# A change to a kernel

A Trainium2 kernel in raw Bass. Each change is traced through the code before it is run; then its result is given, and at the end why.

## The inputs

The reference program's inputs, by name, type and shape:

~~~text
x: float32 [8, 100, 128]
ctx_1024: float32 [8, 1444, 128]
L0_xattn_enc_in_w: float32 [384, 128]
L0_xattn_enc_in_b: float32 [384]
L0_xattn_enc_out_w: float32 [128, 128]
L0_xattn_enc_out_b: float32 [128]
L0_xattn_enc_ff1_w: float32 [512, 128]
L0_xattn_enc_ff1_b: float32 [512]
L0_xattn_enc_ff2_w: float32 [128, 512]
L0_xattn_enc_ff2_b: float32 [128]
L0_xattn_enc_n1_s: float32 [128]
L0_xattn_enc_n1_b: float32 [128]
L0_xattn_enc_n2_s: float32 [128]
L0_xattn_enc_n2_b: float32 [128]
L0_xattn_enc_rel: float32 [256, 16]
L0_xattn_dec_sa_in_w: float32 [384, 128]
L0_xattn_dec_sa_in_b: float32 [384]
L0_xattn_dec_sa_out_w: float32 [128, 128]
L0_xattn_dec_sa_out_b: float32 [128]
L0_xattn_dec_ca_in_w: float32 [384, 128]
L0_xattn_dec_ca_in_b: float32 [384]
L0_xattn_dec_ca_out_w: float32 [128, 128]
L0_xattn_dec_ca_out_b: float32 [128]
L0_xattn_dec_ff1_w: float32 [512, 128]
L0_xattn_dec_ff1_b: float32 [512]
L0_xattn_dec_ff2_w: float32 [128, 512]
L0_xattn_dec_ff2_b: float32 [128]
L0_xattn_dec_n1_s: float32 [128]
L0_xattn_dec_n1_b: float32 [128]
L0_xattn_dec_n2_s: float32 [128]
L0_xattn_dec_n2_b: float32 [128]
L0_xattn_dec_n3_s: float32 [128]
L0_xattn_dec_n3_b: float32 [128]
L0_xattn_dec_rel_self: float32 [256, 16]
L0_xattn_dec_rel_cross: float32 [256, 16]
L1_xattn_in_proj_w: float32 [384, 128]
L1_xattn_in_proj_b: float32 [384]
L1_xattn_out_w: float32 [128, 128]
L1_xattn_out_b: float32 [128]
L1_xattn_score_w: float32 [1, 128]
L1_xattn_score_b: float32 [1]
~~~

## The kernel

This version passes the check below. Parts that the changes do not touch are left out, as marked.

~~~python
import concourse.bass as bass
from concourse import mybir
from contextlib import ExitStack
B, T, Q, D, H, HD = 8, 1444, 100, 128, 16, 8
TOPK = 10
KT, NT = 121, 12
LAST = T - KT * (NT - 1)
CH, NC = 4 * KT, 3
CW = [CH, CH, T - 2 * CH]
QC, NQ = T // 4, 4
MD = 128
HALO = MD - 2
NPROD = 9 * HD
NSTEP = 3 * NT
ROWS = NPROD + NSTEP + 3
SUB = 32
BW = SUB + 2 * HALO
# ... lines 18 to 37 left out
GLEN = SW + KT - 1
RLEN = BW + SUB
G0 = STRIP0 + KT - 1
DTS = dict(fp32=mybir.dt.float32, bf16=mybir.dt.bfloat16, fp32r=mybir.dt.float32r)
class Mem:
    pass
def hinted_loop(nc, eng, start, end):
    return nc.Fori(start, end, engines=[eng.engine], hint_back_edge=True)
def setup_phase(nc, m):
    fp32, bf16 = DTS["fp32"], DTS["bf16"]
    ALU, ACT = mybir.AluOpType, mybir.ActivationFunctionType
    ctx = ExitStack()
    with ctx:
        sb = lambda name, shape, dt: ctx.enter_context(nc.sbuf_tensor(name, shape, dt))
        sem = lambda name: nc.alloc_semaphore(name)
        band = sb("band", [128, H, BW], fp32)
        rest = sb("rest", [128, H, BW], fp32)
        piece = [sb(f"band_piece{s}", [128, H, BW], bf16) for s in range(3)]
        left = sb("left", [128, H], fp32)
# ... lines 57 to 138 left out
    ctx = ExitStack()
    with ctx:
        sb = lambda name, shape, dt: ctx.enter_context(nc.sbuf_tensor(name, shape, dt))
        x = sb("x", [128, NC, CH], fp32)
        xc = sb("xc", [128, NC, CH], fp32)
        sq = sb("sq", [128, NC, CH], fp32)
        sd = sb("sd", [128, NC, CH], fp32)
# ... lines 146 to 216 left out
            def load(b):
                for c in range(NC):
                    n, w = b * NC + c, CW[c]
                    pool.wait_ge(centred, slot_free(n))
                    pool.dma_start(x[:, c, 0:w], m.inputs["ctx"][b, :, CH * c:CH * c + w]).then_inc(x_in[c], 16)
# ... lines 222 to 329 left out
SLOTS = 4
# ... lines 331 to 344 left out
def wait_alone(eng, signal, value, passed):
    eng.wait_ge(signal, value)
    eng.sem_inc(passed, 1)
def rows_of(t):
    return KT if t < NT - 1 else LAST
def strips_of(rows):
    return [(SUB * i, min(SUB, rows - SUB * i)) for i in range(4)]
def attention_phase(nc, m):
    fp32, bf16 = DTS["fp32"], DTS["bf16"]
    ALU, ACT, AX = mybir.AluOpType, mybir.ActivationFunctionType, mybir.AxisListType
    ctx = ExitStack()
    with ctx:
        sb = lambda name, shape, dt: ctx.enter_context(nc.sbuf_tensor(name, shape, dt))
        sem = lambda name: nc.alloc_semaphore(name)
        queries = [sb(f"queries{j}", [ROWS, KT * NT], bf16) for j in range(SLOTS)]
        keys = [sb(f"keys{j}", [ROWS, T], bf16) for j in range(SLOTS)]
# ... lines 361 to 363 left out
        ident3 = sb("ident3", [3 * SUB, SUB], bf16)
# ... lines 365 to 368 left out
        shift = sb("shift", [KT, NT], fp32)
        shift_rest = sb("shift_rest", [KT, NT], fp32)
        pieces = sb("pieces", [128, 3, 32], bf16)
# ... lines 372 to 377 left out
        loaded = [sem(f"a_loaded{j}") for j in range(SLOTS)]
# ... lines 379 to 383 left out
        scored = sem("a_scored")
        maxed = sem("a_maxed")
        lowered = sem("a_lowered")
        split_step = sem("a_split_step")
# ... lines 388 to 391 left out
        exp_out = sem("a_exp_out")
        multiplied = sem("a_multiplied")
        unit_done = sem("a_unit_done")
        copied = sem("a_copied")
        passed = {e: sem(f"a_passed_{e}") for e in ("pool", "sp", "dve")}
# ... lines 397 to 421 left out
            def load(u, h, b, j):
                wait_alone(pool, unit_done, u + 1, passed["pool"])
                first = h * HD
                for s in range(3):
                    src = m.d_qp[b, s:s + 1, bass.ds(first, HD), :].to_broadcast([3, HD, T])
                    pool.dma_start(queries[j][24 * s:24 * s + 24, 0:T], src).then_inc(loaded[j], 16)
                    pool.dma_start(keys[j][24 * s:24 * s + 24, :], m.d_kp[b, :, bass.ds(first, HD), :]).then_inc(loaded[j], 16)
                pool.dma_start(keys[j][NPROD:NPROD + NSTEP, :], m.d_step[bass.ds(h, 1), :, :].rearrange("o r t -> (o r) t")).then_inc(loaded[j], 16)
                pool.dma_start(band[j][:, :, :], m.d_band[bass.ds(h, 1), :, :, :].rearrange("o r i w -> (o r) i w")).then_inc(loaded[j], 16)
                pool.dma_start(v_in[j][:, :], m.d_v[b, bass.ds(h, 1), :, :].rearrange("o p x -> (o p) x")).then_inc(loaded[j], 16)
# ... lines 432 to 517 left out
            def maximum(u, j, i, ns):
                for n in ns:
                    t, half = n // NH, n % NH
                    rows = rows_of(t)
                    x0 = HALF * half - KT * t + STRIP0
                    wait_alone(dve, scored, u * NA + n + 1, passed["dve"])
                    block_ps = a_ps[0:rows, 2 * half:2 * half + 2, 0:KC]
                    nc.vector.tensor_tensor_reduce(
                        out=block_ps, in0=block_ps, in1=strip[i][0:rows, x0:x0 + HALF].rearrange("p (c x) -> p c x", c=2), scale=1.0, scalar=-3e38,
                        op0=ALU.add, op1=ALU.max, accum_out=tops[j % 2][0:rows, t, half:half + 1]).then_inc(maxed, 1)
# ... lines 528 to 631 left out
        def _(act):
# ... lines 633 to 636 left out
            def exponentiate(u, ts):
                for t in ts:
                    rows = rows_of(t)
# ... lines 640 to 648 left out
            def unit(u, i):
# ... lines 650 to 658 left out
def context_phase(nc, m):
    fp32, bf16 = DTS["fp32"], DTS["bf16"]
    ALU, ACT = mybir.AluOpType, mybir.ActivationFunctionType
    ctx = ExitStack()
    with ctx:
        sb = lambda name, shape, dt: ctx.enter_context(nc.sbuf_tensor(name, shape, dt))
        sem = lambda name: nc.alloc_semaphore(name)
        den = sb("den", [B * H, T], fp32)
        x, att, inv, x1, xc, sq, sd, xn, kc, kl = (sb(f"c_{n}", [128, NC, CH], fp32) for n in ("x", "att", "inv", "x1", "xc", "sq", "sd", "xn", "kc", "kl"))
# ... lines 668 to 675 left out
        passed = sem("c_passed")
        loaded, x_loaded, kl_st, kc_st, vl_st, vc_st = ([sem(f"c_{n}{c}") for c in range(NC)] for n in ("loaded", "x_loaded", "kl_st", "kc_st", "vl_st", "vc_st"))
        block = ctx.enter_context(nc.Block())
        @block.sync
        def _(sp):
# ... lines 681 to 686 left out
            with hinted_loop(nc, sp, 0, B) as b:
# ... lines 688 to 692 left out
                for store, ready, src, dst in ((vl_st, vl_out, vl, m.d_vl), (vc_st, vc_out, vc, m.d_vc)):
                    for c in range(NC):
                        n = b * NC + c
                        sp.wait_ge(ready, done(n))
                        part = src[:, c, :, :, :].rearrange("p t g x -> p t (g x)") if src is vc else src[:, c, :, :]
# ... lines 698 to 725 left out
        def _(pe):
            for s in (proj, mean, var, f2_mm, kl_mm, kc_mm, vl_mm, vc_mm):
                pe.sem_inc(s, NC)
            def keys_values(b, chunks, src, k_name, v_name, ready, k_mm, v_mm, k_free, v_free):
                for c in chunks:
# ... lines 731 to 737 left out
                    for t in range(4):
                        rows = min(KT, w - KT * t)
# ... lines 740 to 778 left out
        def _(act):
# ... lines 780 to 782 left out
            def keys_values(b, chunks, k, v, k_name, k_mm, v_mm, k_out, v_out, k_st, v_st):
                for c in chunks:
# ... lines 785 to 790 left out
                    full = w // KT
# ... lines 792 to 818 left out
        def _(dve):
# ... lines 820 to 825 left out
            with hinted_loop(nc, dve, 0, B) as b:
# ... lines 827 to 837 left out
                for c in range(NC):
                    n, w = b * NC + c, CW[c]
                    dve.wait_ge(dev, done(n))
                    nc.vector.reciprocal(sd[:, c, 0:w], sd[:, c, 0:w]).then_inc(recip, 1)
                    dve.wait_ge(recip, done(n))
                    nc.vector.tensor_tensor(xc[:, c, 0:w], xc[:, c, 0:w], sd[:, c, 0:w], ALU.mult).then_inc(scaled, 1)
                for c in range(NC):
                    n, w = b * NC + c, CW[c]
                    dve.wait_ge(f2_mm, done(n))
                    nc.vector.scalar_tensor_tensor(out=x1[:, c, 0:w], in0=f2_ps[:, 0:w], scalar=m.column("e_b2"), in1=x1[:, c, 0:w], op0=ALU.add, op1=ALU.add).then_inc(mem, 1)
NB = 2
# ... lines 849 to 861 stand in the diff
                pe.wait_ge(src_ready, i + 1)
            self.nc.tensor.matmul(mean_ps[i][:, 0:HW], self.m.mean_w[:, :], src[:, i, :], start=True, stop=True).then_inc(self.mean, 1)
        for i in range(NB):
            pe.wait_ge(self.squared, i + 1)
            self.nc.tensor.matmul(var_ps[i][:, 0:HW], self.m.mean_w[:, :], self.sq[:, i, :], start=True, stop=True).then_inc(self.var, 1)
    def vector(self, dve, src, mean_ps):
        ALU = mybir.AluOpType
        for i in range(NB):
            dve.wait_ge(self.mean, i + 1)
            self.nc.vector.tensor_tensor(self.xc[:, i, :], src[:, i, :], mean_ps[i][:, 0:HW], ALU.subtract).then_inc(self.centred, 1)
        for i in range(NB):
            dve.wait_ge(self.dev, i + 1)
            self.nc.vector.reciprocal(self.sd[:, i, :], self.sd[:, i, :]).then_inc(self.recip, 1)
            dve.wait_ge(self.recip, i + 1)
            self.nc.vector.tensor_tensor(self.xc[:, i, :], self.xc[:, i, :], self.sd[:, i, :], ALU.mult).then_inc(self.scaled, 1)
    def gpsimd(self, pool):
        for i in range(NB):
            pool.wait_ge(self.centred, i + 1)
            self.nc.gpsimd.tensor_tensor(self.sq[:, i, :], self.xc[:, i, :], self.xc[:, i, :], mybir.AluOpType.mult).then_inc(self.squared, 1)
    def scalar(self, act, var_ps):
        ACT = mybir.ActivationFunctionType
        for i in range(NB):
            act.wait_ge(self.var, i + 1)
            self.nc.scalar.activation(self.sd[:, i, :], var_ps[i][:, 0:HW], ACT.Sqrt, bias=self.m.eps[:, 0:1]).then_inc(self.dev, 1)
        for i in range(NB):
            act.wait_ge(self.scaled, i + 1)
            self.nc.scalar.activation(self.out[:, i, :], self.xc[:, i, :], ACT.Identity, scale=self.m.column(self.scale), bias=self.m.column(self.shift)).then_inc(self.normed, 1)
def target_self_phase(nc, m):
    fp32 = DTS["fp32"]
    ALU, ACT, AX = mybir.AluOpType, mybir.ActivationFunctionType, mybir.AxisListType
    ctx = ExitStack()
    with ctx:
        sb = lambda name, shape: ctx.enter_context(nc.sbuf_tensor(f"s_{name}", shape, fp32))
        sem = lambda name: nc.alloc_semaphore(f"s_{name}")
# ... lines 896 to 902 stand in the diff
        top, total = sb("top", [Q, H]), sb("total", [Q, H])
# ... lines 904 to 910 stand in the diff
             "inverted", "turned_mm", "turned_out", "averaged", "scaled", "biased_o", "back", "att_out", "proj", "y_out", "cq_mm", "cq_out"))
        passed = {e: sem(f"passed_{e}") for e in ("pool", "dve", "act")}
        block = ctx.enter_context(nc.Block())
        mean_ps, var_ps = [bank[:, i, :] for i in (0, 1)], [bank[:, i, :] for i in (2, 3)]
        def in_pairs(eng, step):
            with hinted_loop(nc, eng, 0, B // 2 - 1) as pair:
# ... lines 917 to 920 left out
        @block.sync
        def _(sp):
            for i in range(NB):
# ... lines 924 to 929 stand in the diff
                pe.sem_inc(s, LEAD)
            pe.sem_inc(turned_mm, 2 * LEAD)
            pe.wait_ge(y_in, 32)
            n1.tensor(pe, m.y, None, mean_ps, var_ps)
            for i in range(NB):
                pe.wait_ge(n1.normed, i + 1)
                nc.tensor.matmul(bank[:, 4 + i, 0:HW], m.weight("s_q"), n1.out[:, i, :], start=True, stop=True).then_inc(q_mm, 1)
# ... lines 937 to 945 left out
            def scores(b, i):
                pe.wait_ge(gathered, b * 3 + 3 + LEAD)
                pe.wait_ge(biased_s, b * 4 + LEAD)
                for h in range(H):
                    last = nc.tensor.matmul(bank[0:Q, h // 4, Q * (h % 4):Q * (h % 4) + Q], qhs[i][:, h, :], kbs[i][:, :], start=True, stop=True)
                    if h % 4 == 3:
                        last.then_inc(scored, 1)
# ... lines 953 to 975 left out
            for i in range(NB):
                pe.wait_ge(n2.normed, i + 1)
                nc.tensor.matmul(bank[:, 6 + i, 0:HW], m.weight("c_q"), n2.out[:, i, :], start=True, stop=True).then_inc(cq_mm, 1)
        @block.gpsimd
        def _(pool):
            for s in (gathered,):
                pool.sem_inc(s, LEAD)
            n1.gpsimd(pool)
# ... lines 984 to 996 stand in the diff
            for s in (expd, turned_out):
                act.sem_inc(s, LEAD)
            n1.scalar(act, var_ps)
            for i in range(NB):
                act.wait_ge(k_mm, i + 1)
                nc.scalar.activation(k[:, 4 * i:4 * i + 4, :].rearrange("p b x -> p (b x)"), bank[:, 6 + i, 0:HW], ACT.Identity, bias=m.column("s_bk")).then_inc(k_out, 1)
# ... lines 1003 to 1016 left out
        def _(dve):
# ... lines 1018 to 1059 left out
            for i in range(NB):
                dve.wait_ge(cq_mm, i + 1)
                nc.vector.tensor_scalar(m.cq[:, 4 * i:4 * i + 4, :].rearrange("p b x -> p (b x)"), bank[:, 6 + i, 0:HW], m.column("c_bq"), SCALE, ALU.add, ALU.mult).then_inc(cq_out, 1)
XSLOTS = 3
PAIR = 2 * HD + 1
GROUPS = 4
GHEADS = H // GROUPS
X0, XC = 482, 481
TURNS = 2 * KT + Q - 1
# ... lines 1069 to 1111 stand in the diff
        def place_turn(v):
            return place(v + 1, 0, GROUPS if v + 1 < B else 0)
        def place_sums(b):
            return place(b + LAG, 0, GROUPS if b + LAG < B else 0) + (1 if b + LAG <= B else 0)
        @block.sync
        def _(sp):
            def load(b):
                if b >= XSLOTS:
                    sp.wait_ge(scored, 2 * NT * (b - XSLOTS + 1))
                sp.dma_start(keys[b % XSLOTS][:, :], m.d_kc[b, :, :]).then_inc(loaded[b % XSLOTS], 16)
            def load_values(b):
# ... lines 1123 to 1138 stand in the diff
            load(2)
            for b in range(XSLOTS, B):
                load(b)
                load_values(b - 1)
            load_values(B - 1)
            sp.wait_ge(sel_in, 16)
        @block.gpsimd
        def _(pool):
            def mask_queries(b):
                if b >= XSLOTS:
# ... lines 1149 to 1170 stand in the diff
            def next_bank(n):
                if n >= BANKS:
                    pe.wait_ge(emptied, n - BANKS + 1)
                return n % BANKS
            def maximum(v, t, groups):
                k, c = t // 3, t % 3
                if t == 0:
                    pe.wait_ge(loaded[v % XSLOTS], 16 * (v // XSLOTS + 1))
                    pe.wait_ge(masked, v + 1)
                lo, w = (0, X0) if c == 0 else (X0 + XC * (c - 1), XC)
                for g in groups:
                    bank = next_bank(place(v, t, g))
# ... lines 1183 to 1193 stand in the diff
                last.then_inc(full, 1)
            def specials(v):
                if v and v <= B:
                    turn(v - 1)
                if v >= LAG:
                    add_up(v - LAG)
            def scores(b, t, half):
                j, n, rows = b % XSLOTS, NT * b + t, rows_of(t)
                groups = range(2 * half, 2 * half + 2)
                if t == 0:
# ... lines 1204 to 1223 stand in the diff
                pe.wait_ge(exp_out, 2 * n + 2)
                if t == 0:
                    pe.wait_ge(v_loaded[b % 2], 16 * (b // 2 + 1))
                    if b:
                        pe.wait_ge(copied, b)
                for r in range(2):
                    for i in range(4):
                        p = 4 * r + i
# ... lines 1232 to 1241 stand in the diff
                ahead = n + AHEAD
# ... lines 1243 to 1264 stand in the diff
                    act.wait_ge(full, place_sums(b - 2) + 1)
                nc.scalar.activation(kept[b % 2][:, :], o_ps[:, 0:4 * Q], ACT.Copy).then_inc(copied, 1)
            for n in range(B * NT):
                rows = rows_of(n % NT)
                if n >= 2:
                    act.wait_ge(multiplied, n - 1)
                for i in range(2):
                    act.wait_ge(scored, 2 * n + i + 1)
                    nc.scalar.activation(probs[n % 2][0:rows, 2 * i:2 * i + 2, :], s_ps[0:rows, 2 * i:2 * i + 2, 0:GHEADS * Q], ACT.Exp).then_inc(exp_out, 1)
                if n % NT == 1 and n > NT:
                    copy_result(n // NT - 1)
            copy_result(B - 1)
        @block.vector
# ... lines 1278 to 1296 stand in the diff
                                                       op0=ALU.add, op1=ALU.max, accum_out=tops[v % 2][:, h, 0:1]).then_inc(emptied, 1)
# ... lines 1298 to 1319 stand in the diff
            def finish(b):
                n = place_sums(b)
                dve.wait_ge(full, n + 1)
                nc.vector.reciprocal(inv[:, :], m_ps[:, n % BANKS, Q:2 * Q]).then_inc(inverted, 1)
                dve.wait_ge(inverted, b + 1)
                nc.vector.tensor_tensor(product[:, :], m_ps[:, n % BANKS, 0:Q], inv[:, :], ALU.mult).then_inc(emptied, 1)
                dve.wait_ge(emptied, n + 1)
                att = m.att[:, :, :].rearrange("p i x -> p (i x)")[:, Q * b:Q * b + Q]
                nc.vector.tensor_scalar(att, product[:, :], m.column("c_bv"), None, ALU.add).then_inc(att_out, 1)
            for v in range(B + LAG):
                if v < B:
                    maximum(v, 0)
                if v and v <= B:
                    turn(v - 1)
                if v >= LAG:
                    finish(v - LAG)
                if v < B:
# ... lines 1337 to 1342 stand in the diff
    ctx = ExitStack()
    with ctx:
        sb = lambda name, shape: ctx.enter_context(nc.sbuf_tensor(f"f_{name}", shape, fp32))
        sem = lambda name: nc.alloc_semaphore(f"f_{name}")
        hid = sb("hid", [128, NB, 4, HW])
# ... lines 1348 to 1352 left out
        before, slots = sb("before", [Q, Q]), sb("slots", [Q, TOPK])
        picked, tq = sb("picked", [128, B * TOPK]), sb("tq", [128, B, TOPK])
        bank = ctx.enter_context(nc.psum_tensor("f_bank", [128, 8, 512], fp32))
# ... lines 1356 to 1455 left out
GR = GH * TOPK
def last_attention_phase(nc, m):
    fp32 = DTS["fp32"]
    ALU, ACT, AX = mybir.AluOpType, mybir.ActivationFunctionType, mybir.AxisListType
    ctx = ExitStack()
    with ctx:
        sb = lambda name, shape: ctx.enter_context(nc.sbuf_tensor(f"l_{name}", shape, fp32))
        sem = lambda name: nc.alloc_semaphore(f"l_{name}")
        keys = [sb(f"keys{i}", [128, T]) for i in range(2)]
# ... lines 1465 to 1467 left out
        top, total = sb("top", [GR, 2]), sb("total", [GR, 2])
# ... lines 1469 to 1473 left out
        s_ps = ctx.enter_context(nc.psum_tensor("l_s_ps", [128, NQ, 512], fp32))
# ... lines 1475 to 1477 left out
        (const_in, gathered, scored, topped, expd, turned_mm, turned_out, averaged, inverted, masked, folded, joined_s, proj, rows_s, placed, out_s, out_st) = (sem(n) for n in (
            "const_in", "gathered", "scored", "topped", "expd", "turned_mm", "turned_out", "averaged", "inverted", "masked", "folded", "joined_s", "proj", "rows_s", "placed", "out_s", "out_st"))
        loaded = [sem(f"loaded{i}") for i in range(2)]
        passed = {e: sem(f"passed_{e}") for e in ("pool", "sp", "act", "dve")}
        block = ctx.enter_context(nc.Block())
        def steps(pair, last=False):
# ... lines 1484 to 1510 left out
        def _(pe):
# ... lines 1512 to 1514 left out
            def scores(b, i, g):
                n = b * 2 + g
                if g == 0:
                    pe.wait_ge(loaded[i], (b - i) * 16 + 32)
                    pe.wait_ge(gathered, b + 1 + LEAD)
                pe.wait_ge(expd, n + LEAD)
                for c in range(NQ):
                    last = nc.tensor.matmul(s_ps[0:GR, c, 0:QC], qh[i][:, GH * g:GH * g + GH, :].rearrange("p h r -> p (h r)"), keys[i][:, QC * c:QC * c + QC], start=True, stop=True)
                last.then_inc(scored, 1)
            def turn(n):
                pe.wait_ge(expd, n + 1 + LEAD)
                pe.wait_ge(turned_out, n + LEAD)
                for t in range(NT):
                    rows = rows_of(t)
                    last = nc.tensor.transpose(t_ps[0:rows, t // 6, GR * (t % 6):GR * (t % 6) + GR], probs[:, :, :].rearrange("p c x -> p (c x)")[:, KT * t:KT * t + rows], m.ident[0:GR, 0:GR])
                last.then_inc(turned_mm, 1)
            def average(i, n):
                pe.wait_ge(turned_out, n + 1 + LEAD)
                pe.wait_ge(masked, n + LEAD)
                for t in range(NT):
                    rows = rows_of(t)
# ... lines 1536 to 1585 left out
        def _(dve):
# ... lines 1587 to 1589 left out
            def maximum(b, i, g):
                dve.wait_ge(scored, b * 2 + g + 1 + LEAD)
                nc.vector.tensor_reduce(top[:, g:g + 1], s_ps[0:GR, :, 0:QC], AX.XY, ALU.max, negate=True).then_inc(topped, 1)
            def batches(pair, last=False):
                for b, i, g, ahead in steps(pair, last):
# ... lines 1595 to 1603 left out
                    if g:
# ... lines 1605 to 1607 left out
                        nc.vector.tensor_tensor(rows_out[:, bass.ds(b, 1), :].rearrange("p o x -> p (o x)"), j_ps[0:TOPK, 128:128 + D], m.row("t_bo")[0:TOPK, :], ALU.add).then_inc(rows_s, 1)
            maximum(0, 0, 0)
            with hinted_loop(nc, dve, 0, B // 2 - 1) as pair:
                batches(pair)
            batches(B // 2 - 1, last=True)
            for b in range(B):
# ... lines 1614 to 1620 stand in the diff
    m.inputs = inputs
    m.out = out
    def dram(name, shape, dt):
        return nc.dram_tensor(name, shape, dt, kind="Internal").ap()
    m.d_qp = dram("d_qp", (B, 3, D, T), bf16)
    m.d_kp = dram("d_kp", (B, 3, D, T), bf16)
# ... lines 1627 to 1633 left out
    m.d_kl, m.d_kc = (dram(n, (B, D, T), fp32) for n in ("d_kl", "d_kc"))
# ... lines 1635 to 1637 left out
    ctx = ExitStack()
    with ctx:
        sb = lambda name, shape, dt: ctx.enter_context(nc.sbuf_tensor(name, shape, dt))
# ... lines 1641 to 1643 left out
        m.ident = sb("ident", [128, 128], fp32)
# ... lines 1645 to 1647 left out
        m.left = sb("left_bias", [128, H], fp32)
        m.right = sb("right_bias", [128, H], fp32)
        m.head_mask = sb("head_mask", [128, H], fp32)
        m.score_b = sb("score_b", [1, 1], fp32)
        m.y = sb("y", [128, NB, HW], fp32)
        m.att = sb("att", [128, NB, HW], fp32)
# ... lines 1654 to 1664 left out
def lay_out(x):
# ... lines 1666 to 1685 left out
    at = lambda p: np.where(p < 0, np.minimum(-p, MD - 1), np.minimum(p, MD - 1) + MD)
    rev = HALO + SUB - 1 - np.arange(RLEN)
    keys, part = np.arange(T), np.arange(128)
# ... lines 1689 to 1697 left out
    own = part[None, None, :] // HD == (8 * np.arange(2)[None, :, None] + group_row[:, None, None] // TOPK)
    cross_sel = np.zeros((128, 2, 4, 128), np.float32)
    for p in range(H // 2):
        for h in range(2):
            for d in range(HD):
                cross_sel[32 * (p % 4) + HD * h + d, 0, 2 * (p // 4) + h, HD * (2 * p + h) + d] = 1
# ... lines 1704 to 1710 stand in the diff
        "w": np.concatenate(w, 1), "vec": np.stack(vec, 1), "rowv": np.stack(rowv),
        "line": np.tile(g(e + "enc_rel")[at(pos)].T, (1, KT)), "rev": np.tile(g(e + "enc_rel")[at(rev)].T, (1, SUB)),
        "edge": np.stack([g(e + "enc_rel")[MD - 1], g(e + "enc_rel")[2 * MD - 1]]),
        "tile_ind": ind.astype(bf16), "q_steps": q_steps.astype(bf16),
        "ones3": np.ones((3, T), bf16), "ident3": np.tile(np.eye(SUB), (3, 1)).astype(bf16),
        "ident": np.eye(128, dtype=np.float32), "mean": np.full((128, 128), 1 / D, np.float32),
        "den_sel": (part[:, None] == part[None, :] // 32 * 32 + HD).astype(np.float32),
        "self_line": line("dec_rel_self", 2 * Q), "cross_line": line("dec_rel_cross", X0 + Q),
        "cross_turn": np.tile(g(e + "dec_rel_cross")[at(2 * KT - 1 - np.arange(TURNS))].T, (1, KT)),
# ... lines 1720 to 1724 left out
        "slots": np.tile(np.arange(TOPK, dtype=np.float32), (Q, 1)),
# ... lines 1726 to 1738 left out
~~~

## The check

Each version is built for the chip and then run in the instruction-level simulator with its race detector on. The run must end, and the outputs must be finite and agree with the reference within bounds. A version can fail by a data race, a semaphore race, a deadlock, NaN or inf, wrong values, a read of memory that it has not written, or a refusal by the build. The simulator fills memory that was never written with NaN and refuses most reads of bytes that still belong to an earlier tile.

## Change 1, to the kernel above

~~~diff
--- before.py
+++ after.py
@@ -849,13 +849,13 @@
 HW = B * Q // NB
 LEAD = 2
 class Norm:
-    def __init__(self, nc, ctx, m, tag, scale, shift):
+    def __init__(self, nc, ctx, m, tag, scale, shift, like=None):
         sem = lambda n: nc.alloc_semaphore(f"{tag}_{n}")
         self.nc, self.m, self.scale, self.shift = nc, m, scale, shift
         self.mean, self.centred, self.squared, self.var, self.dev, self.recip, self.scaled, self.normed = (
             sem(n) for n in ("mean", "centred", "squared", "var", "dev", "recip", "scaled", "normed"))
         sb = lambda n: ctx.enter_context(nc.sbuf_tensor(f"{tag}_{n}", [128, NB, HW], mybir.dt.float32))
-        self.xc, self.sq, self.sd, self.out = sb("xc"), sb("sq"), sb("sd"), sb("out")
+        self.xc, self.sq, self.sd, self.out = (like.xc, like.sq, like.sd, like.out) if like else (sb("xc"), sb("sq"), sb("sd"), sb("out"))
     def tensor(self, pe, src, src_ready, mean_ps, var_ps):
         for i in range(NB):
             if src_ready is not None:
@@ -896,7 +896,10 @@
         q, k = sb("q", [128, B, Q]), sb("k", [128, B, Q])
         v = sb("v", [Q, B, D])
         bias, mask = sb("bias", [Q, H, Q]), sb("mask", [Q, Q])
-        att = sb("att", [128, NB, HW])
+        att = m.att
+        raw = sb("raw", [KT, H * Q])
+        pieces = [ctx.enter_context(nc.sbuf_tensor(f"s_piece{p}", [KT, H * Q], DTS["bf16"])) for p in range(PIECES)]
+        x = m.cross
         qhs, kbs, vbs, probss = ([sb(f"{n}{i}", shape) for i in range(2)] for n, shape in (
             ("qh", [128, H, Q]), ("kb", [128, Q]), ("vb", [Q, D]), ("probs", [Q, H, Q])))
         turned = sb("turned", [Q, H, Q])
@@ -904,7 +907,7 @@
         out, biased = sb("o", [Q, D]), sb("biased", [Q, D])
         bank = ctx.enter_context(nc.psum_tensor("s_bank", [128, 8, 512], fp32))
         n1 = Norm(nc, ctx, m, "n1", "d_n1s", "d_n1b")
-        n2 = Norm(nc, ctx, m, "n2", "d_n2s", "d_n2b")
+        n2 = Norm(nc, ctx, m, "n2", "d_n2s", "d_n2b", like=n1)
         (y_in, const_in, masked, q_mm, k_mm, v_mm, q_out, k_out, v_out, gathered, scored, biased_s, topped, shifted, expd, summed,
          inverted, turned_mm, turned_out, averaged, scaled, biased_o, back, att_out, proj, y_out, cq_mm, cq_out) = (sem(n) for n in (
              "y_in", "const_in", "masked", "q_mm", "k_mm", "v_mm", "q_out", "k_out", "v_out", "gathered", "scored", "biased_s", "topped", "shifted", "expd", "summed",
@@ -924,6 +927,34 @@
                 sp.dma_start(m.y[:, i, :], m.inputs["tgt"][:, HW * i:HW * i + HW]).then_inc(y_in, 16)
             sp.dma_start(bias[:, :, :], bass.AP(m.inputs["self_line"].tensor, Q - 1, [[2 * Q - 1, Q], [Q * 2 * Q, H], [1, Q]])).then_inc(const_in, 16)
             sp.dma_start(mask[:, :], m.inputs["causal"]).then_inc(const_in, 16)
+            sp.dma_start(x.edge[:, :], m.inputs["cross_edge"].to_broadcast([128, H])).then_inc(x.const_in, 16)
+            sp.dma_start(x.masks[:, :, :], m.inputs["cross_masks"].rearrange("p (k h) -> p k h", k=2)).then_inc(x.const_in, 16)
+            sp.dma_start(x.ident3[:, :], m.inputs["ident3"]).then_inc(x.const_in, 16)
+            def load_bias(k):
+                src = bass.AP(m.inputs["cross_line"].tensor, k * Q * (X0 + Q) + Q - 1, [[X0 + Q - 1, Q], [GHEADS * Q * (X0 + Q), GROUPS], [1, X0]])
+                sp.dma_start(x.bias[:, k:H:GHEADS, :], src).then_inc(x.bias_in[k], 16)
+            def load_raw(t):
+                if t:
+                    sp.wait_ge(x.cut, PIECES * t)
+                src = bass.AP(m.inputs["cross_turn"].tensor, (1 - t) * KT + KT - 1, [[TURNS - 1, KT], [KT * TURNS, H], [1, Q]])
+                sp.dma_start(raw[:, :].rearrange("p (h x) -> p h x", h=H), src).then_inc(x.turn_in, 16)
+            def place_pieces(t):
+                for p in range(PIECES):
+                    if p == 0 and t == 0:
+                        sp.wait_ge(x.cleared, 1)
+                    sp.wait_ge(x.cut, PIECES * t + p + 1)
+                    for i, (a, w) in enumerate(strips_of(KT)):
+                        sp.dma_start(x.near[SUB * p:SUB * p + w, t, i, :], pieces[p][a:a + w, :]).then_inc(x.near_in, 16)
+            load_bias(0)
+            load_raw(0)
+            load_bias(1)
+            sp.dma_start(x.keys[:, :], m.d_kc[0, :, :]).then_inc(x.loaded, 16)
+            place_pieces(0)
+            load_raw(1)
+            load_bias(2)
+            load_bias(3)
+            place_pieces(1)
+            sp.wait_ge(x.near_in, 16 * 4 * PIECES * 2)
         @block.tensor
         def _(pe):
             for s in (scored, averaged, back):
@@ -984,13 +1015,53 @@
             pool.wait_ge(q_out, 2)
             pool.wait_ge(k_out, 2)
             pool.wait_ge(v_out, 2)
-            with hinted_loop(nc, pool, 0, B // 2) as pair:
-                for i in range(2):
-                    b = pair * 2 + i
-                    wait_alone(pool, averaged, b - 1 + LEAD, passed["pool"])
-                    nc.gpsimd.tensor_tensor(qhs[i][:, :, :], q[:, bass.ds(b, 1), :].to_broadcast([128, H, Q]), m.head_mask[:, :].unsqueeze(2).to_broadcast([128, H, Q]), ALU.mult).then_inc(gathered, 1)
-                    nc.gpsimd.tensor_copy(kbs[i][:, :], k[:, bass.ds(b, 1), :].rearrange("p o x -> p (o x)")).then_inc(gathered, 1)
-                    nc.gpsimd.tensor_copy(vbs[i][:, :], v[:, bass.ds(b, 1), :].rearrange("p o x -> p (o x)")).then_inc(gathered, 1)
+            def gather(b):
+                i = b % 2
+                pool.wait_ge(averaged, b - 1 + LEAD)
+                nc.gpsimd.tensor_tensor(qhs[i][:, :, :], q[:, b:b + 1, :].to_broadcast([128, H, Q]), m.head_mask[:, :].unsqueeze(2).to_broadcast([128, H, Q]), ALU.mult).then_inc(gathered, 1)
+                nc.gpsimd.tensor_copy(kbs[i][:, :], k[:, b, :]).then_inc(gathered, 1)
+                nc.gpsimd.tensor_copy(vbs[i][:, :], v[:, b, :]).then_inc(gathered, 1)
+            def lower_bias(k):
+                pool.wait_ge(x.const_in, 48)
+                pool.wait_ge(x.bias_in[k], 16)
+                part = x.bias[:, k:H:GHEADS, :]
+                nc.gpsimd.tensor_tensor(part, part, x.edge[0:Q, k:H:GHEADS].unsqueeze(2).to_broadcast([Q, GROUPS, X0]), ALU.subtract).then_inc(x.biased, 1)
+            def lower_raw(t):
+                pool.wait_ge(x.const_in, 48)
+                pool.wait_ge(x.turn_in, 16 * t + 16)
+                near = raw[:, :].rearrange("p (h x) -> p h x", h=H)
+                nc.gpsimd.tensor_tensor(near, near, x.edge[0:KT, :].unsqueeze(2).to_broadcast([KT, H, Q]), ALU.subtract).then_inc(x.split, 1)
+            def cut_first(t):
+                if t:
+                    pool.wait_ge(x.near_in, 16 * 4 * PIECES * t)
+                pool.wait_ge(x.split, 2 * t + 1)
+                nc.gpsimd.tensor_copy(pieces[0][:, :], raw[:, :]).then_inc(x.cut, 1)
+                pool.wait_ge(x.cut, PIECES * t + 1)
+                nc.gpsimd.tensor_tensor(raw[:, :], raw[:, :], pieces[0][:, :], ALU.subtract).then_inc(x.split, 1)
+            def cut_rest(t):
+                pool.wait_ge(x.split, 2 * t + 2)
+                nc.gpsimd.tensor_copy(pieces[1][:, :], raw[:, :]).then_inc(x.cut, 1)
+                pool.wait_ge(x.cut, PIECES * t + 2)
+                nc.gpsimd.tensor_tensor(pieces[2][:, :], raw[:, :], pieces[1][:, :], ALU.subtract).then_inc(x.cut, 1)
+            nc.gpsimd.memset(x.near[:, :, 3, :], 0.0).then_inc(x.cleared, 1)
+            gather(0)
+            gather(1)
+            lower_bias(0)
+            lower_raw(0)
+            gather(2)
+            cut_first(0)
+            gather(3)
+            cut_rest(0)
+            gather(4)
+            lower_bias(1)
+            lower_raw(1)
+            gather(5)
+            cut_first(1)
+            gather(6)
+            cut_rest(1)
+            gather(7)
+            lower_bias(2)
+            lower_bias(3)
             n2.gpsimd(pool)
         @block.scalar
         def _(act):
@@ -1069,43 +1140,53 @@
 AHEAD = NT + 2
 LAG = 3
 BANKS = 3
+ORDER = (2, 3, 0, 1)
+PIECES = 3
+class CrossInputs:
+    def __init__(self, nc, ctx):
+        fp32, bf16 = DTS["fp32"], DTS["bf16"]
+        sb = lambda name, shape, dt=fp32: ctx.enter_context(nc.sbuf_tensor(f"x_{name}", shape, dt))
+        sem = lambda name: nc.alloc_semaphore(f"x_{name}")
+        self.edge, self.masks, self.ident3 = sb("edge", [128, H]), sb("masks", [128, 2, GHEADS]), sb("ident3", [PIECES * SUB, SUB], bf16)
+        self.bias = sb("bias", [Q, H, X0])
+        self.near = sb("near", [PIECES * SUB, 2, 4, H * Q], bf16)
+        self.keys = sb("keys0", [128, T])
+        self.const_in, self.biased, self.turn_in, self.cleared, self.split, self.cut, self.near_in, self.loaded = (
+            sem(n) for n in ("const_in", "biased", "turn_in", "cleared", "split", "cut", "near_in", "loaded0"))
+        self.bias_in = [sem(f"bias_in{k}") for k in range(GHEADS)]
 def target_cross_phase(nc, m):
-    fp32, fp32r = DTS["fp32"], DTS["fp32r"]
+    fp32, bf16 = DTS["fp32"], DTS["bf16"]
     ALU, ACT, AX = mybir.AluOpType, mybir.ActivationFunctionType, mybir.AxisListType
     ctx = ExitStack()
     with ctx:
         sb = lambda name, shape: ctx.enter_context(nc.sbuf_tensor(f"x_{name}", shape, fp32))
         sem = lambda name: nc.alloc_semaphore(f"x_{name}")
-        keys = [sb(f"keys{j}", [128, T]) for j in range(XSLOTS)]
+        x = m.cross
+        keys = [x.keys] + [sb(f"keys{j}", [128, T]) for j in range(1, XSLOTS)]
         qs = [sb(f"qs{j}", [128, GHEADS, Q]) for j in range(XSLOTS)]
         vals = [sb(f"vals{j}", [KT, NT, H // 2 * PAIR]) for j in range(2)]
         probs = [sb(f"probs{j}", [KT, GROUPS, GHEADS * Q]) for j in range(2)]
-        bias = sb("bias", [Q, H, X0])
-        bias_t = sb("bias_t", [KT, 2, H, Q])
-        bias_h, bias_l = sb("bias_h", [KT, 2, H, Q]), sb("bias_l", [KT, 2, H, Q])
-        edge = sb("edge", [128, H])
-        masks = sb("masks", [128, 2, GHEADS])
+        sb16 = lambda name, shape: ctx.enter_context(nc.sbuf_tensor(f"x_{name}", shape, bf16))
+        bias, masks = x.bias, x.masks
         sel = sb("sel", [128, 2, 4, 128])
-        unit, ones = sb("unit", [128, 128]), sb("ones", [128, KT])
+        unit, ones = sb16("unit", [128, 128]), sb16("ones", [128, KT])
         tops = [sb(f"tops{i}", [Q, H, 3]) for i in range(2)]
         top = sb("top", [Q, H])
-        pieces = sb("pieces", [Q, 128])
-        shift = [sb(f"shift{i}", [128, GHEADS, Q]) for i in range(2)]
+        rest = sb("rest", [Q, H])
+        pieces = sb16("pieces", [Q, 128])
+        shift = [sb16(f"shift{i}", [128, GHEADS, Q]) for i in range(2)]
         kept = [sb(f"kept{i}", [128, 4 * Q]) for i in range(2)]
         inv, product = sb("inv", [128, Q]), sb("product", [128, Q])
         s_ps = ctx.enter_context(nc.psum_tensor("x_s_ps", [128, GROUPS, 512], fp32))
         m_ps = ctx.enter_context(nc.psum_tensor("x_m_ps", [128, BANKS, 512], fp32))
         o_ps = ctx.enter_context(nc.psum_tensor("x_o_ps", [128, 512], fp32))
-        (const_in, sel_in, turn_in, turn_low, turn_high, turn_ready, biased, dve_biased, filled, masked, full, emptied, topped, split_step, shifted,
-         scored, exp_out, multiplied, copied, inverted, scaled, att_out) = (sem(n) for n in (
-             "const_in", "sel_in", "turn_in", "turn_low", "turn_high", "turn_ready", "biased", "dve_biased", "filled", "masked", "full", "emptied", "topped", "split_step", "shifted",
-             "scored", "exp_out", "multiplied", "copied", "inverted", "scaled", "att_out"))
-        bias_in = [sem(f"bias_in{k}") for k in range(GHEADS)]
-        loaded = [sem(f"loaded{j}") for j in range(XSLOTS)]
+        (sel_in, filled, masked, full, emptied, topped, split_step, shifted, scored, exp_out, multiplied, copied, inverted, scaled, att_out) = (sem(n) for n in (
+             "sel_in", "filled", "masked", "full", "emptied", "topped", "split_step", "shifted", "scored", "exp_out", "multiplied", "copied", "inverted", "scaled", "att_out"))
+        loaded = [x.loaded] + [sem(f"loaded{j}") for j in range(1, XSLOTS)]
         v_loaded = [sem(f"v_loaded{j}") for j in range(2)]
         block = ctx.enter_context(nc.Block())
         def place(v, t, g):
-            before = GROUPS * (NT * min(v, B) + (t if v < B else 0)) + g
+            before = GROUPS * (NT * min(v, B) + (t if v < B else 0)) + (ORDER.index(g) if g < GROUPS else g)
             turns = max(0, min(v + (t >= 1), B + 1) - 1)
             sums = max(0, v + (t >= 1) - LAG)
             return before + turns + sums
@@ -1123,16 +1204,7 @@
                 if b >= 2:
                     sp.wait_ge(multiplied, NT * (b - 1))
                 sp.dma_start(vals[b % 2][:, :, :], m.d_vc[b, :, :, :]).then_inc(v_loaded[b % 2], 16)
-            sp.dma_start(edge[:, :], m.inputs["cross_edge"].to_broadcast([128, H])).then_inc(const_in, 16)
-            sp.dma_start(masks[:, :, :], m.inputs["cross_masks"].rearrange("p (k h) -> p k h", k=2)).then_inc(const_in, 16)
-            load(0)
-            for k in range(GHEADS):
-                src = bass.AP(m.inputs["cross_line"].tensor, k * Q * (X0 + Q) + Q - 1, [[X0 + Q - 1, Q], [GHEADS * Q * (X0 + Q), GROUPS], [1, X0]])
-                sp.dma_start(bias[:, k:H:GHEADS, :], src).then_inc(bias_in[k], 16)
             load(1)
-            for t in range(2):
-                src = bass.AP(m.inputs["cross_turn"].tensor, (1 - t) * KT + KT - 1, [[TURNS - 1, KT], [KT * TURNS, H], [1, Q]])
-                sp.dma_start(bias_t[:, t, :, :], src).then_inc(turn_in, 16)
             load_values(0)
             sp.dma_start(sel[:, :, :, :], m.inputs["cross_sel"].rearrange("p (k e c) -> p k e c", k=2, e=4)).then_inc(sel_in, 16)
             load_values(1)
@@ -1149,22 +1221,7 @@
                     pool.wait_ge(scored, 2 * NT * (b - XSLOTS + 1))
                 nc.gpsimd.tensor_tensor(qs[b % XSLOTS][:, :, :], m.cq[:, b, :].unsqueeze(1).to_broadcast([128, GHEADS, Q]),
                                         masks[:, 0, :].unsqueeze(2).to_broadcast([128, GHEADS, Q]), ALU.mult).then_inc(masked, 1)
-            pool.wait_ge(const_in, 32)
-            mask_queries(0)
-            for k in range(1, GHEADS):
-                pool.wait_ge(bias_in[k], 16)
-                for g in range(GROUPS):
-                    h = GHEADS * g + k
-                    nc.gpsimd.tensor_tensor(bias[:, h, :], bias[:, h, :], edge[0:Q, h:h + 1].to_broadcast([Q, X0]), ALU.subtract).then_inc(biased, 1)
-                if k == 1:
-                    mask_queries(1)
-            pool.wait_ge(turn_in, 32)
-            for t in range(2):
-                nc.gpsimd.tensor_tensor(bias_t[:, t, :, :], bias_t[:, t, :, :], edge[0:KT, :].unsqueeze(2).to_broadcast([KT, H, Q]), ALU.subtract).then_inc(turn_low, 1)
-            for t in range(2):
-                pool.wait_ge(turn_high, t + 1)
-                nc.gpsimd.tensor_tensor(bias_l[:, t, :, :].bitcast(fp32r), bias_t[:, t, :, :], bias_h[:, t, :, :], ALU.subtract).then_inc(turn_ready, 1)
-            for b in range(2, B):
+            for b in range(B):
                 mask_queries(b)
         @block.tensor
         def _(pe):
@@ -1183,11 +1240,13 @@
                     nc.tensor.matmul(m_ps[0:Q, bank, 0:w], qs[v % XSLOTS][32 * g:32 * g + 32, k, :], keys[v % XSLOTS][32 * g:32 * g + 32, lo:lo + w], start=True, stop=True).then_inc(full, 1)
             def turn(v):
                 bank = next_bank(place_turn(v))
-                pe.wait_ge(split_step, 2 * v + 2)
-                nc.tensor.transpose(m_ps[:, bank, 0:Q], pieces[:, :], m.ident[0:Q, 0:Q]).then_inc(full, 1)
+                pe.wait_ge(split_step, 4 * v + 4)
+                nc.tensor.matmul(m_ps[:, bank, 0:Q], pieces[:, :], unit[0:Q, 0:Q], start=True, stop=True).then_inc(full, 1)
             def add_up(b):
                 bank = next_bank(place_sums(b))
                 pe.wait_ge(copied, b + 1)
+                if b == 0:
+                    pe.wait_ge(sel_in, 16)
                 for k in range(2):
                     for e in range(4):
                         last = nc.tensor.matmul(m_ps[:, bank, Q * k:Q * k + Q], sel[:, k, e, :], kept[b % 2][:, Q * e:Q * e + Q], start=(e == 0), stop=(e == 3), skip_group_check=True)
@@ -1204,20 +1263,19 @@
                     pe.wait_ge(shifted, b + 1)
                 if n:
                     pe.wait_ge(exp_out, 2 * n - 1 + half)
+                if n == 0:
+                    pe.wait_ge(x.near_in, 16 * 4 * PIECES * 2)
                 if t < 2:
-                    if b == 0:
-                        pe.wait_ge(turn_ready, t + 1)
-                    for piece in (bias_h, bias_l):
-                        for g in groups:
-                            nc.tensor.matmul(s_ps[0:rows, g, 0:GHEADS * Q], unit[0:KT, 0:rows].bitcast(fp32r),
-                                             piece[:, t, GHEADS * g:GHEADS * g + GHEADS, :].rearrange("p h x -> p (h x)").bitcast(fp32r),
-                                             start=piece is bias_h, stop=False, skip_group_check=True)
+                    for g in groups:
+                        for i, (p, w) in enumerate(strips_of(rows)):
+                            nc.tensor.matmul(s_ps[p:p + w, g, 0:GHEADS * Q], x.ident3[:, 0:w], x.near[:, t, i, GHEADS * Q * g:GHEADS * Q * g + GHEADS * Q],
+                                             start=True, stop=False, skip_group_check=True)
                 for g in groups:
                     nc.tensor.matmul(s_ps[0:rows, g, 0:GHEADS * Q], keys[j][32 * g:32 * g + 32, KT * t:KT * t + rows],
                                      qs[j][32 * g:32 * g + 32, :, :].rearrange("p h x -> p (h x)"), start=t >= 2, stop=False, skip_group_check=True)
                 for g in groups:
-                    last = nc.tensor.matmul(s_ps[0:rows, g, 0:GHEADS * Q], ones[32 * g:32 * g + 8, 0:rows].bitcast(fp32r),
-                                            shift[b % 2][32 * g:32 * g + 8, :, :].rearrange("p h x -> p (h x)").bitcast(fp32r), start=False, stop=True, skip_group_check=True)
+                    last = nc.tensor.matmul(s_ps[0:rows, g, 0:GHEADS * Q], ones[32 * g:32 * g + PIECES * GHEADS, 0:rows],
+                                            shift[b % 2][32 * g:32 * g + PIECES * GHEADS, :, :].rearrange("p h x -> p (h x)"), start=False, stop=True, skip_group_check=True)
                 last.then_inc(scored, 1)
             def multiply(b, t):
                 n, rows = NT * b + t, rows_of(t)
@@ -1232,10 +1290,9 @@
                         last = nc.tensor.matmul(o_ps[32 * i:32 * i + PAIR, 2 * Q * r:2 * Q * r + 2 * Q], vals[b % 2][0:rows, t, PAIR * p:PAIR * p + PAIR],
                                                 probs[n % 2][0:rows, p // 2, 2 * Q * (p % 2):2 * Q * (p % 2) + 2 * Q], start=(t == 0 and r == 0), stop=(t == NT - 1), skip_group_check=True)
                 last.then_inc(multiplied, 1)
-            pe.wait_ge(sel_in, 16)
-            pe.wait_ge(filled, 3)
+            pe.wait_ge(filled, 4)
             for n in range(AHEAD):
-                maximum(n // NT, n % NT, range(GROUPS))
+                maximum(n // NT, n % NT, ORDER)
                 if n == NT:
                     specials(1)
             for n in range(B * NT):
@@ -1243,22 +1300,19 @@
                 v, t = ahead // NT, ahead % NT
                 scores(n // NT, n % NT, 0)
                 if v < B:
-                    maximum(v, t, range(2))
-                scores(n // NT, n % NT, 1)
+                    maximum(v, t, ORDER[0:2])
                 if n:
                     multiply((n - 1) // NT, (n - 1) % NT)
+                scores(n // NT, n % NT, 1)
                 if v < B:
-                    maximum(v, t, range(2, GROUPS))
+                    maximum(v, t, ORDER[2:4])
                 if t == 0:
                     specials(v)
             multiply(B - 1, NT - 1)
             add_up(B - 1)
         @block.scalar
         def _(act):
-            nc.scalar.activation(unit[:, :].bitcast(fp32r), m.ident[:, :], ACT.Copy).then_inc(filled, 1)
-            for t in range(2):
-                act.wait_ge(turn_low, t + 1)
-                nc.scalar.activation(bias_h[:, t, :, :].bitcast(fp32r), bias_t[:, t, :, :], ACT.Copy).then_inc(turn_high, 1)
+            nc.scalar.activation(unit[:, :], m.ident[:, :], ACT.Copy).then_inc(filled, 1)
             def copy_result(b):
                 act.wait_ge(multiplied, NT * b + NT)
                 if b >= 2:
@@ -1278,19 +1332,14 @@
         def _(dve):
             nc.vector.memset(ones[:, :], 1.0).then_inc(filled, 1)
             nc.vector.memset(o_ps[:, 0:4 * Q], 0.0).then_inc(filled, 1)
-            nc.vector.memset(pieces[:, :], 0.0)
-            dve.wait_ge(const_in, 32)
-            dve.wait_ge(bias_in[0], 16)
-            for g in range(GROUPS):
-                h = GHEADS * g
-                nc.vector.tensor_scalar(bias[:, h, :], bias[:, h, :], edge[0:Q, h:h + 1], None, ALU.subtract).then_inc(dve_biased, 1)
-            dve.wait_ge(dve_biased, GROUPS)
+            nc.vector.memset(pieces[:, :], 0.0).then_inc(filled, 1)
+            dve.wait_ge(filled, 4)
             def maximum(v, t):
                 k, c = t // 3, t % 3
-                for g in range(GROUPS):
+                for g in ORDER:
                     h, n = GHEADS * g + k, place(v, t, g)
-                    if v == 0 and c == 0 and k:
-                        dve.wait_ge(biased, GROUPS * (k - 1) + g + 1)
+                    if v == 0 and c == 0:
+                        dve.wait_ge(x.biased, k + 1)
                     dve.wait_ge(full, n + 1)
                     if c == 0:
                         nc.vector.tensor_tensor_reduce(out=m_ps[0:Q, n % BANKS, 0:X0], in0=m_ps[0:Q, n % BANKS, 0:X0], in1=bias[:, h, :], scale=1.0, scalar=-3e38,
@@ -1298,22 +1347,26 @@
                     else:
                         nc.vector.tensor_reduce(tops[v % 2][:, h, c:c + 1], m_ps[0:Q, n % BANKS, 0:XC], AX.X, ALU.max).then_inc(emptied, 1)
             def lower(v):
-                dve.wait_ge(emptied, place(v, NT - 1, GROUPS - 1) + 1)
+                dve.wait_ge(emptied, place(v, NT - 1, ORDER[-1]) + 1)
                 nc.vector.tensor_reduce(top[:, :], tops[v % 2][:, :, :], AX.X, ALU.max, negate=True).then_inc(topped, 1)
                 dve.wait_ge(topped, v + 1)
                 if v:
                     dve.wait_ge(full, place_turn(v - 1) + 1)
-                at = lambda s: pieces[:, :].rearrange("p (g r) -> p g r", g=GROUPS)[:, :, s:2 * GHEADS:2]
-                high = top[:, :].rearrange("p (g h) -> p g h", g=GROUPS)
-                nc.vector.tensor_copy(at(0).bitcast(fp32r), high).then_inc(split_step, 1)
-                dve.wait_ge(split_step, 2 * v + 1)
-                nc.vector.tensor_tensor(at(1), high, at(0), ALU.subtract).then_inc(split_step, 1)
+                at = lambda s: pieces[:, :].rearrange("p (g r) -> p g r", g=GROUPS)[:, :, s:PIECES * GHEADS:PIECES]
+                high, left = (z[:, :].rearrange("p (g h) -> p g h", g=GROUPS) for z in (top, rest))
+                nc.vector.tensor_copy(at(0), high).then_inc(split_step, 1)
+                dve.wait_ge(split_step, 4 * v + 1)
+                nc.vector.tensor_tensor(left, high, at(0), ALU.subtract).then_inc(split_step, 1)
+                dve.wait_ge(split_step, 4 * v + 2)
+                nc.vector.tensor_copy(at(1), left).then_inc(split_step, 1)
+                dve.wait_ge(split_step, 4 * v + 3)
+                nc.vector.tensor_tensor(at(2), left, at(1), ALU.subtract).then_inc(split_step, 1)
             def turn(v):
                 n = place_turn(v)
                 dve.wait_ge(full, n + 1)
                 if v >= 2:
                     dve.wait_ge(scored, 2 * NT * (v - 1))
-                nc.vector.tensor_tensor(shift[v % 2][:, :, :].bitcast(fp32r), m_ps[:, n % BANKS, 0:Q].unsqueeze(1).to_broadcast([128, GHEADS, Q]),
+                nc.vector.tensor_tensor(shift[v % 2][:, :, :], m_ps[:, n % BANKS, 0:Q].unsqueeze(1).to_broadcast([128, GHEADS, Q]),
                                         masks[:, 1, :].unsqueeze(2).to_broadcast([128, GHEADS, Q]), ALU.mult).then_inc(shifted, 1)
                 dve.wait_ge(shifted, v + 1)
                 dve.sem_inc(emptied, 1)
@@ -1337,6 +1390,12 @@
                     for t in range(1, NT):
                         maximum(v, t)
                     lower(v)
+def target_attention_phases(nc, m):
+    ctx = ExitStack()
+    with ctx:
+        m.cross = CrossInputs(nc, ctx)
+        target_self_phase(nc, m)
+        target_cross_phase(nc, m)
 def target_forward_phase(nc, m):
     fp32 = DTS["fp32"]
     ALU, ACT, AX = mybir.AluOpType, mybir.ActivationFunctionType, mybir.AxisListType
@@ -1614,7 +1673,7 @@
                 dve.wait_ge(placed, b // 4 * 4 + 4)
                 nc.vector.scalar_tensor_tensor(out=final[:, b, :], in0=m.tok[:, b, :], scalar=m.kept[:, b:b + 1], in1=s_ps[0:Q, b // 4, D * (b % 4):D * (b % 4) + D], op0=ALU.mult, op1=ALU.add).then_inc(out_s, 1)
 PHASES = [setup_phase, norm_and_project_phase, attention_phase, context_phase,
-          target_self_phase, target_cross_phase, target_forward_phase, last_attention_phase]
+          target_attention_phases, target_forward_phase, last_attention_phase]
 def build(nc, inputs, out):
     fp32, bf16 = DTS["fp32"], DTS["bf16"]
     m = Mem()
@@ -1704,7 +1763,7 @@
                 cross_sel[32 * (p % 4) + 2 * HD, 1, 2 * (p // 4) + h, HD * (2 * p + h) + d] = 1
     cross_masks = np.zeros((128, 2, GHEADS), np.float32)
     cross_masks[:, 0] = part[:, None] % 32 // HD == np.arange(GHEADS)[None, :]
-    cross_masks[:, 1] = part[:, None] % 32 // 2 == np.arange(GHEADS)[None, :]
+    cross_masks[:, 1] = part[:, None] % 32 // PIECES == np.arange(GHEADS)[None, :]
     bf16 = mybir.dt.np(mybir.dt.bfloat16)
     return {
         "ctx": g("ctx_1024").transpose(0, 2, 1), "tgt": g("x").transpose(2, 0, 1).reshape(D, B * Q),
~~~

### Trace

1. The diff, hunk by hunk.
- `Norm` gains `like`; n2 can take n1's xc, sq, sd, out.
- The self phase uses `m.att` for att and adds `raw` and three bf16 `pieces`; n2 is built `like=n1`.
- Sync in the self phase gains loads of edge, masks, ident3, bias, raw and keys0, and places pieces into `x.near`.
- Pool's gather loop is unrolled, with `lower_bias`, `lower_raw`, `cut_first`, `cut_rest` between the gathers.
- `CrossInputs` owns the shared buffers and semaphores.
- `ORDER = (2, 3, 0, 1)` enters `place`, both `maximum` functions and `lower`.
- The cross phase loses its own loads and fp32r pieces; pieces, shift, unit and ones become bf16.
- `turn` becomes a matmul; `scores` uses `x.near`; `multiply` moves before the second half of scores.
- Filled counts 4, split_step counts 4 per batch, and the mask divides by PIECES.

2. Shared norm buffers. Can n2 overwrite something n1's readers still need? PE waits `n1.normed` before the q matmuls, so ACT's reads of xc are over; the sq reads end in `var`, which ACT waits on before `dev`; DVE's sd reads end in `scaled`, which ACT waits on. n2 works on the projected result at the end of the phase, downstream of all of these. It closes.

3. Piece pipeline in the self phase. `const_in` gets three DMAs, 48, matching the waits. For t=0: turn_in 16, `lower_raw` gives split 1, `cut_first` gives cut 1 and split 2, `cut_rest` gives cut 2 and 3. Sync's `place_pieces(0)` waits cut 1, 2, 3 and issues 3*4 DMAs, near_in 192. `load_raw(1)` waits cut 3, after the last read of raw. `cut_first(1)` waits near_in 192 before overwriting pieces[0], and no DMA for t=1 is issued before cut 4, so no later increment can fill that wait. t=1 ends at split 4, cut 6, near_in 384, which sync awaits. No cycle: pool reaches `lower_raw(1)` only after `cut_rest(0)`, exactly what `load_raw(1)` needs.

4. Does near have unwritten rows? `strips_of(121)` gives widths 32, 32, 32, 25. Strip 3 leaves rows 25..31 of each piece; pool's memset of `x.near[:, :, 3, :]` zeroes them, and sync waits `cleared` before the first placement. The 96-row contraction reads only written bytes.

5. Gathers. `gather(b)` waits `averaged` at b-1+2: 1, 2, 3, ... 8 for b=7. That covers average(b-2), the last reader of slot b%2, and gathered rises 3 per batch as before. GpSimd readers of a preceding Pool result (raw, pieces[0], pieces[1]) each sit behind a semaphore wait, as the Trainium skill's GPSIMD engine reference requires of reads across its cores.

6. Cross operands. Unit, ones, o_ps and the pieces memset give filled 4. The columns `s:12:3` in each group of 32 give heads at 3h+s, and the mask `part % 32 // 3` agrees with them; ones and shift use rows 32g..32g+11. Score strips start at partitions 0, 32, 64, 96, so each `start=True` clears a different quadrant (Trainium skill, PSUM); all four quadrants of the bank are started before the keys matmul accumulates.

7. Bank sequence, first trips. `place(0,0,g)` for g=2,3,0,1 gives 0,1,2,3, and both PE and DVE walk ORDER. `place_turn(0)` = place(1,0,4): g=4 is not below GROUPS, so before=48+4, turns 0, giving 52. PE has issued 48+4 maxima by `specials(1)`, so 52 is right. `lower` uses ORDER[-1]=1, index 3: the last item.

8. Middle trip: `place_turn(3)` = place(4,0,4) = 192+4+3+1 = 200. Before it come 196 maxima, turns 0..2 and sum 0: 200. It agrees.

9. Last trips: what does g=0 mean where no maxima remain? `place_turn` reads `place(v + 1, 0, GROUPS if v + 1 < B else 0)`. At v=7 this is place(8,0,0). The new term is `ORDER.index(0)` = 2, formerly 0. before = 4*12*8+2 = 386; turns = min(8,9)-1 = 7; sums = 5; the result is 398. The items really issued before turn(7) are 384 maxima, 7 turns, 5 sums: 396. The number is two too high.

10. The effect on PE at n=82, ahead=96, `specials(8)`. `turn(7)`: `next_bank(398)` waits emptied 396, which DVE reaches after all 396 items. Split_step 32 comes from `lower(7)`. The matmul fires and full becomes 397. Next, `add_up(5)`: `place_sums(5)` = place(8,0,0)+1 = 399, so PE waits emptied 397.

11. DVE at v=8. `turn(7)` has n=398 and executes `dve.wait_ge(full, n + 1)`, full at least 399. Full is 397. The next producer of full is PE's `add_up(5)`, which waits for emptied 397; that increment is DVE's `dve.sem_inc(emptied, 1)` at the end of `turn(7)`. Each waits for the other. Could another engine raise either one? The printed lines put full on PE matmuls only and emptied on DVE instructions only. The cycle stands.

12. Other places. PE now runs multiply(n-1), needing exp_out 2n, before scores half 1, which needs exp_out 2n as well; ACT's exponentials for n-1 need scored 2n, already issued. Keys0 arrives under x.loaded at 16, the value PE awaits. Late users of `place` in `finish(5..7)` carry the same offset, but are met after the hang.

13. The self-phase pipeline and bf16 operands hold on the printed lines. The tail of `place` is certain on every schedule: at batch index 8 DVE awaits full 399 while PE, with full at 397, awaits emptied 397. The forecast is a deadlock in the cross phase.

Verdict before the run: it deadlocks (chance of passing: 4 in 100).

### Result

The version deadlocked.

~~~text
DeadlockException: Deadlock detected!
simulate(): machine quiescent with 58 timeline(s) still parked — deadlock:
  core 0 I-13626: parked on SemWait { wait: SyncWait { sync_type: semaphore, id: 167, ant_name: Some("x_scored"), wait_mode: sem_ge_imm, wait_value: Some(48), wait_reg: None }, receive_overhead_ns: 0 }
  core 0 I-13652: parked on SemWait { wait: SyncWait { sync_type: semaphore, id: 167, ant_name: Some("x_scored"), wait_mode: sem_ge_imm, wait_value: Some(48), wait_reg: None }, receive_overhead_ns: 35 }
  core 0 I-14200: parked on SemWait { wait: SyncWait { sync_type: semaphore, id: 170, ant_name: Some("x_copied"), wait_mode: sem_ge_imm, wait_value: Some(1), wait_reg: None }, receive_overhead_ns: 29 }
[cut]
~~~

## Trying a fix

The cut message parks `x_copied` at 1 and `x_scored` at 48, before the tail of steps 9-11. The moved `multiply` set it off. At n=13 PE runs `multiply(1, 0)`, which waits `copied` 1, before `scores(1, 1, 1)`. ACT calls `copy_result(0)` only at n=13, after awaiting `scored` 28, but `scored` stays at 27, short of the 48 for `load(4)` and `mask_queries(4)`. The copy needs only `multiplied` 12, issued by PE at n=12. Calling it at the end of ACT's n=12 supplies `copied` in time and keeps the moved `multiply`. The same patch mends the hidden tail fault: with no maxima left, `ORDER.index(0)` adds 2, giving 398 for item 396, so `place` must add the index only while v < B.

~~~diff
--- before.py
+++ after.py
@@ -1187,5 +1187,5 @@
         block = ctx.enter_context(nc.Block())
         def place(v, t, g):
-            before = GROUPS * (NT * min(v, B) + (t if v < B else 0)) + (ORDER.index(g) if g < GROUPS else g)
+            before = GROUPS * (NT * min(v, B) + (t if v < B else 0)) + (ORDER.index(g) if v < B and g < GROUPS else g)
             turns = max(0, min(v + (t >= 1), B + 1) - 1)
             sums = max(0, v + (t >= 1) - LAG)
@@ -1326,5 +1326,5 @@
                     act.wait_ge(scored, 2 * n + i + 1)
                     nc.scalar.activation(probs[n % 2][0:rows, 2 * i:2 * i + 2, :], s_ps[0:rows, 2 * i:2 * i + 2, 0:GHEADS * Q], ACT.Exp).then_inc(exp_out, 1)
-                if n % NT == 1 and n > NT:
+                if n and n % NT == 0:
                     copy_result(n // NT - 1)
             copy_result(B - 1)
~~~

At n=12 the copy waits `multiplied` 12, already issued before the second half of scores; PE then meets `copied` 1 at n=13. For b >= 2 the copy at n=12(b+1) also waits on `add_up(b-2)`, issued 14 steps earlier. The tail items become 396, 397, 398, 399 on both sides. The remaining risk is a race or wrong value in the new bf16 path that the deadlock hid; the printed waits and masks there agree, so a pass is likely. Chance of passing: 85 in 100.

The patched version passed the check.

The pass confirms that the copy after n=12 breaks the cycle; the patched version was not run on a chip. It cures the fault and keeps the moved `multiply`. It gives up having ACT issue the exponentials of n=13 before the copy, though these await `multiplied` 12 anyway. The `place` hunk was not tested alone, so the tail hang is unproven by a run; `place_turn` and `place_sums` were other places to mend it.

## Why change 1 failed

The rule that decides the case comes from the code: a queue cannot pass its own wait, so nothing behind a wait may be needed by that wait's producer. Before the change the second half of scores stood ahead of `multiply` on PE, so ACT could finish its exponentials and copy. A chip would hang too. For the tail, an index into ORDER counts maxima, so it may be added only where maxima remain.

The trace in hindsight. The outcome was reached by a wrong cause. Step 12 met the moved `multiply` but checked only exp_out; it left out `pe.wait_ge(copied, b)` and the place of `copy_result`. Step 13 forecasts the deadlock in the cross phase rightly, but is false in "certain on every schedule: at batch index 8": PE parks at n=13, so n=82 is never reached. The arithmetic of steps 9 to 11 recounts: 398 against 396 items, full 397 against 399 awaited. It is a second, later fault in the failing code, hidden by the first (its hang not run). Step 2's "n2 works on the projected result" rested on left-out lines.

To carry over. When a block is moved ahead of another on one engine, list every wait inside it, the conditional first-trip ones included, and check that each one's producer does not itself need what the moved block now delays.
